# A change to a kernel

A Trainium2 kernel in raw Bass. Each change is traced through the code before it is run; then its result is given, and at the end why.

## The inputs

From the reference program:

~~~python
kernel_name = 'mk_conv_preact_d2_conv_nchw128_r2_985831'
~~~

The reference program's inputs, by name, type and shape:

~~~text
x: float32 [16, 64, 64, 64]
L0_conv_w_in: float32 [128, 64]
L0_conv_b_in: float32 [128]
L0_conv_kg_w1: float32 [128, 128]
L0_conv_kg_b1: float32 [128]
L0_conv_kg_w2: float32 [1152, 128]
L0_conv_kg_b2: float32 [1152]
L0_conv_w_out: float32 [64, 128]
L0_conv_b_out: float32 [64]
L1_conv_w_off: float32 [18, 64, 3, 3]
L1_conv_b_off: float32 [18]
L1_conv_w_mask: float32 [9, 64, 3, 3]
L1_conv_b_mask: float32 [9]
L1_conv_w_def: float32 [64, 64, 3, 3]
L1_conv_w_1x1: float32 [64, 91, 1, 1]
L1_conv_b_1x1: float32 [64]
L1_conv_bn_gamma: float32 [64]
L1_conv_bn_beta: float32 [64]
L1_conv_bn_mean: float32 [64]
L1_conv_bn_var: float32 [64]
~~~

## The kernel

This version passes the check below. Parts that the changes do not touch are left out, as marked.

~~~python
from contextlib import ExitStack
import concourse.bass as bass
from concourse import mybir
F32 = mybir.dt.float32
I32 = mybir.dt.int32
ALU = mybir.AluOpType
ACT = mybir.ActivationFunctionType
B, C, H, W = 16, 64, 64, 64
HID = 2 * C
PIX = H * W
KK = 9
CH = 512
NCH = PIX // CH
# ... lines 14 to 17 left out
TR = H + 1
REC = 2 * C
OM = 41
MROW = 32
EPS = 1e-5
PE_TAPS = 6
CONV_STEPS = KK - PE_TAPS
KERNEL_STEPS = 8
CONV_SUMS = KK * NCH // 2
PAIRS = KK // 2
GROUPS = PAIRS + 1
COPIES = GROUPS + 1
PXC = 2 * KK + KK
GRID_X, GRID_Y = OM, OM + 1
CROW = OM + 2
HATS0 = (3, 4, 7)
HATS = (0, 1, 2, 3, 4, 7)
HG = 7
# ... lines 36 to 58 stand in the diff
PLAN_HAT = ((1, "hat_rows"), (1, "hat_up 0"), (3, "hat_up 1"), (4, "hat_post 0"), (5, "hat_out 0"), (5, "hat_up 2"), (6, "hat_post 1"),
            (7, "hat_out 1"), (7, "hat_up 3"), (8, "hat_post 2"), (KK, "hat_post 3"))
PLAN_NEXT_HAT = ((1, "hat_y"), (3, "hat_part"), (4, "hat_x"), (6, "hat_mask"), (8, "hat_weigh"), (KK, "hat_select"))
def has_hat(q):
    return q < B * NCH and q % NCH in (HATS if q >= NCH else HATS0)
def hats_before(q):
    return sum(has_hat(i) for i in range(q))
def taps_before(q):
    return q * KK - hats_before(q)
def groups_of(q):
    return PAIRS if has_hat(q) else GROUPS
def groups_before(q):
    return q * GROUPS - hats_before(q)
def copies_before(q):
    return q * COPIES - 2 * hats_before(q)
# ... lines 74 to 85 stand in the diff
    return isinstance(n, int) and n == 0
def group(b, g, plan, sample, steps):
    done = 0
    for units, step in plan:
# ... lines 90 to 98 stand in the diff
MEAN, VAR, POOL, UNITS, KERN = 400, 401, 402, 403, 404
MATH_STEPS = 17
IDX_STEP = 11
THROTTLE = {0: 1, 2: 2, 4: 3, 6: 4, 7: 5}
REC_SLOT = 16 * NCH // 2
LAST = (TR * PW - PIX) // 2
FIRST_ROWS = 16
FIRST_GROUPS = ((0, 1), (1, 1), (2, 2), (4, 2), (6, 2))
BY_DVE = (1, 3, 4, 5, 6, 7)
FIRST_SUMS = 2 * KK + (NCH - 2) * CONV_STEPS
REC0 = 1 + len(BY_DVE)
ACT_COPIES = tuple(sum(c not in BY_DVE for c in range(n + 1)) for n in range(NCH))
def build(nc, ins, out):
    table = nc.dram_tensor("patch_table", (2 * TR, PW, REC), F32).ap()
    table_rows = table.rearrange("r x d -> (r x) d")
    x = ins["x"].rearrange("b c h w -> b c (h w)")
    y = out.rearrange("b c h w -> b c (h w)")
    with ExitStack() as ctx:
# ... lines 117 to 156 left out
        xb = sb("xb", [128, 2, PIX])
# ... lines 158 to 172 left out
        stat1 = sb("stat1", [128, NCH, 6])
# ... lines 174 to 204 left out
        yo_ps = ps("yo_ps")
# ... lines 206 to 220 left out
        clip, mished = sem("clip"), sem("mished")
        exp_done, ln_done, tanh_done = sem("exp_done"), sem("ln_done"), sem("tanh_done")
        yo_mm, x1_done, st_done = sem("yo_mm"), sem("x1_done"), sem("st_done")
# ... lines 224 to 229 left out
        px_mm, px_done = sem("px_mm"), sem("px_done")
# ... lines 231 to 236 left out
        hat_chosen, hat_lines, hat_mm, hat_scaled = sem("hat_chosen"), sem("hat_lines"), sem("hat_mm"), sem("hat_scaled")
# ... lines 238 to 257 left out
        def span(c):
            return bass.ds(c * CH, CH)
# ... lines 260 to 274 left out
        def inner(buf, lo, hi, r0, c0):
            return buf[lo:hi, bass.ds(r0, ROWS), c0:c0 + W]
        block = ctx.enter_context(nc.Block())
        @block.sync
        def _(sp):
# ... lines 280 to 283 left out
            def load_x(n, h):
                if not is_first(n):
                    sp.wait_ge(x_in[h], n * 16)
                sp.dma_start(xb[C * h:C * h + C, n % 2, :], x[n, :, :] if isinstance(n, int) else x[bass.ds(n, 1), :, :].rearrange("o c p -> (o c) p")).then_inc(x_in[h], 16)
            def store_last(n):
                sp.wait_ge(last_rec, n + 1)
                dst = table_rows[bass.ds((n % 2) * (TR * PW) + PIX, 2 * LAST), :].rearrange("(t p) d -> p t d", p=LAST)
                sp.dma_start(dst, rec_l.rearrange("p (t d) -> p t d", t=2)).then_inc(last_out, 16)
            def store_chunk(n, c):
                sp.wait_ge(rec_done, n * NCH + (c + 2))
                dst = table_rows[bass.ds((n % 2) * (TR * PW) + c * CH, CH), :].rearrange("(p t) d -> p (t d)", t=TILES)
# ... lines 295 to 302 left out
            def load_hat_image(n):
# ... lines 304 to 308 left out
                for r in range(2 * HI):
                    i, upper = r // 2, r % 2
                    t = HT if r < 2 * HI - 1 else 1
                    row = n % 2 * TR + HG * r
                    src = table[row:row + 2 * t - 1:2, 1:1 + W, :].rearrange("t x d -> x t d")
                    sp.dma_start(hat_image[C * upper:C * upper + C, n % 2, i, 0:t, :], src).then_inc(hat_in, 16)
            def store_out(b, g):
                sp.wait_ge(oc_done, b * NCH + g + 2)
                dst = y[b, :, span(g)] if isinstance(b, int) else y[bass.ds(b, 1), :, span(g)].rearrange("o c p -> (o c) p")
                sp.dma_start(dst, oc[:, :]).then_inc(oc_out, 16)
            sp.dma_start(xb[C:, 0, 0:PIX // 2], x[0, :, 0:PIX // 2]).then_inc(x_first, 16)
            sp.dma_start(xb[C:, 0, PIX // 2:], x[0, :, PIX // 2:]).then_inc(x_in[1], 16)
# ... lines 321 to 372 left out
        def _(pool):
# ... lines 374 to 378 left out
            def image(b):
# ... lines 380 to 382 left out
                for two in range(0, NCH // 2):
                    for i in range(2):
                        q = b * NCH + two * 2 + i
                        pool.wait_ge(ixu_done, q + 1)
                        for k in range(KK - 1 if has_hat(q) else KK):
                            if k in THROTTLE and q > 0:
                                pool.wait_ge(tap_mm, GROUPS + groups_before(q - 1) + min(THROTTLE[k], groups_of(q - 1)))
                            for t in range(TILES):
                                pool.indirect_dma_start(gat[:, k, t * 2 * REC:(t + 1) * 2 * REC], None, table_rows,
                                                        bass.IndirectOffsetOnAxis(ixu[:, i, k, t:t + 1], 0)).then_inc(gathered[k], 16)
# ... lines 393 to 395 left out
        def _(pe):
# ... lines 397 to 401 left out
            def warm_up(columns, times):
                for _ in range(times):
                    pe.matmul(z_ps[:, 0:columns], xb[C:, 0, 0:128], xb[C:, 0, 0:columns], start=True, stop=True)
            def x_mean(n):
                pe.wait_ge(kernel_dve, n * KERNEL_STEPS + 1)
                if n > 1:
                    pe.wait_ge(rec_done, n * NCH + 1)
                pe.matmul(steps_ps(n)[:, MEAN:MEAN + 1], pair2[C:, :], aggr0[C:, 0:1], start=True, stop=True).then_inc(kernel_pe, 1)
            def x_var(n):
                pe.wait_ge(kernel_dve, n * KERNEL_STEPS + 4)
                pe.matmul(steps_ps(n)[:, VAR:VAR + 1], pair2[C:, :], sq0[C:, :], start=True, stop=True).then_inc(kernel_pe, 1)
            def x_norm(n):
                pe.wait_ge(kernel_dve, n * KERNEL_STEPS + 6)
                pe.matmul(steps_ps(n)[:, POOL:POOL + 1], w_in[C:, :], dev0[C:, :], start=True, stop=True).then_inc(kernel_pe, 1)
            def hidden_units(n):
                pe.wait_ge(kernel_act, n * 3 + 2)
                pe.matmul(steps_ps(n)[:, UNITS:UNITS + 1], kg_w1[:, :], pooled[:, :], start=True, stop=True).then_inc(kernel_pe, 1)
            def kernels(n):
                pe.wait_ge(kernel_act, n * 3 + 3)
                for k in range(KK):
                    m = pe.matmul(steps_ps(n)[:, KERN + k:KERN + k + 1], kg_w2[:, k, :], hcx[:, :], start=True, stop=True)
                m.then_inc(kernel_pe, 1)
            def banks_free(n):
                pe.wait_ge(x1_done, n * NCH + 1)
                pe.wait_ge(rec_done, n * NCH + 1)
                pe.wait_ge(px_done, n * NCH + 1)
            def hidden(n, s):
                if s == 0 and n == 1:
                    pe.wait_ge(set_dve, 1)
                elif s == 0 and n > 1:
# ... lines 432 to 439 left out
            def taps(s, j):
                if s == 1 and j == 0:
                    pe.wait_ge(xh_done, NCH + 2)
                if s == 3:
                    pe.wait_ge(mished, j + 1)
# ... lines 445 to 448 left out
            def project(n, s, buf=0):
                for j in range(2):
                    q = n * NCH + s * 2 + j
                    pe.wait_ge(mished, q + 1)
                    if n == 0 and s > 0:
                        pe.wait_ge(x1_done, s * 2 + 1)
                    pe.matmul(project_ps(n, j)[:, :], w_out[:, :], mish[buf][:, j, :], start=True, stop=True).then_inc(yo_mm, 1)
            def group_mean(n):
                pe.wait_ge(gn_dve, n * GN_STEPS + 1)
                pe.matmul(stat_ps(n)[:, 0:1], pair2[:, :], aggr1[:, 0:1], start=True, stop=True).then_inc(gn_pe, 1)
            def group_var(n):
                pe.wait_ge(gn_dve, n * GN_STEPS + 4)
                pe.matmul(stat_ps(n)[:, 1:2], pair2[:, :], sq1[:, :], start=True, stop=True).then_inc(gn_pe, 1)
            def last_row(n):
                pe.wait_ge(np_done, n * 2 + 2)
                for t in range(2):
                    m = pe.transpose(row_ps(n)[0:LAST, (t + 1) * REC:(t + 2) * REC], np_runs[:, PIX + t * LAST:PIX + (t + 1) * LAST], ident[:, :])
                m.then_inc(last_mm, 1)
            def to_table(n, c):
                q = n * NCH + c
                if c == 0:
                    pe.wait_ge(last_rec, n + 1)
                pe.wait_ge(rec_done, q + 1)
                for t in range(TILES):
                    m = pe.transpose(tr_ps[:, t * 128:(t + 1) * 128], np_runs[:, c * CH + t:(c + 1) * CH:TILES], ident[:, :])
                m.then_inc(tr_mm, 1)
            def first_table(c):
# ... lines 476 to 481 left out
                elif c - 2 in BY_DVE:
# ... lines 483 to 489 left out
            def first_offsets(c):
                pe.wait_ge(om_act, c + 2)
                offsets(0, c, 1)
# ... lines 493 to 498 left out
                    for j in range(2):
                        m = pe.matmul(om_ps[C * j:C * j + OM, :], w_om[:, i, :], inner(np1, 0, 128, (s * 2 + j) * ROWS + 2 * (i // 3), i % 3),
                                      start=(i == 0), stop=(i == 5))
                m.then_inc(om_mm, 2)
            def offsets(n, c, j, lo=0, hi=6):
                for i in range(lo, hi):
                    m = pe.matmul((om_ps, yo_ps)[j][0:OM, :], w_om[:, i, :], inner(np1, 0, 128, c * ROWS + 2 * (i // 3), i % 3),
                                  start=(i == 0), stop=(i == 5))
                if hi == 6:
                    m.then_inc(om_mm, 1)
            def pixels_of(n, tile, t, last):
                rows = slice(side(n), side(n) + OM)
                m = pe.matmul(pixel_ps(n)[:, t * PXC:(t + 1) * PXC], cat[rows, tile * 128:(tile + 1) * 128], to_px[rows, :], start=True, stop=True)
                if last:
                    m.then_inc(px_mm, last_tiles[t])
            ups, after_px = [0], []
            last_tiles = {TILES - 1: 1, 2 * TILES - 1: 2}
            def to_pixels(n, s):
                pe.wait_ge(om_done, n * NCH + s * 2 + 2)
                if n > 0 and ups[0]:
                    pe.wait_ge(hat_scaled, ups[0])
                if n > 0:
                    after_px.append(n * NCH + s * 2 + 3)
                for t in range(2 * TILES):
                    pixels_of(n, s * 2 * TILES + t, t, t == 2 * TILES - 1)
            def first_pixels(n, c):
                if c == 0:
                    pe.wait_ge(last_rec, n + 1)
                pe.wait_ge(om_done, n * NCH + c + 1)
                pe.wait_ge(px_done, n * NCH + c + 1)
                for t in range(TILES):
                    pixels_of(n, c * TILES + t, t, t == TILES - 1)
            def transposes(q, p):
                pe.wait_ge(summed, KK + taps_before(q) + min(2 * p + 2, KK))
                pe.wait_ge(tap_done, copies_before(q) + p + 2)
                for t in range(TILES if p < PAIRS else TILES // 2):
                    m = pe.transpose(tap_ps[0][:, t * 128:(t + 1) * 128], pairs[:, p, t, :] if p < PAIRS else single[:, t, :], ident[:, :])
                m.then_inc(tap_mm, 1)
# ... lines 537 to 540 left out
            def product(q, p):
                pe.wait_ge(tap_done, copies_before(q) + p + 3)
                if p == 0:
                    rows = slice(side(q // NCH), side(q // NCH) + OM)
                    to_z(w_cat[rows, :], cat[rows, span(q % NCH)], start=True)
# ... lines 546 to 568 left out
            def hat_y(q):
                h = hats_before(q)
                rows = slice(side(q // NCH), side(q // NCH) + CROW)
                if h == 0:
                    pe.wait_ge(hat_consts, ALL_HAT)
                else:
                    pe.wait_ge(hat_chosen, HI * h)
                pe.wait_ge(px_done, (q // NCH + 1) * NCH + 1)
                pe.matmul(hat_rows_ps[:, :], hat_sel[rows, 0, :], cat[rows, span(q % NCH)], start=True, stop=True).then_inc(hat_spread, 1)
            def hat_x(q):
                h = hats_before(q)
                rows = slice(side(q // NCH), side(q // NCH) + CROW)
                pe.wait_ge(hat_parted, h + 1)
                pe.matmul(hat_rows_ps[:, :], hat_sel[rows, 1, :], cat[rows, span(q % NCH)], start=True, stop=True).then_inc(hat_spread, 1)
            def hat_mask(q):
                h = hats_before(q)
                rows = slice(side(q // NCH), side(q // NCH) + CROW)
                pe.wait_ge(hat_act, 4 * h + 3)
                pe.matmul(hat_rows_ps[:, :], hat_sel[rows, 2, :], cat[rows, span(q % NCH)], start=True, stop=True).then_inc(hat_spread, 1)
            def hat_up(q, t):
# ... lines 589 to 597 left out
                if t % 2 == 0:
                    if after_px:
                        pe.wait_ge(px_done, after_px.pop())
# ... lines 601 to 610 left out
            x_mean(0)
            warm_up(128, 1)
            x_var(0)
            warm_up(128, 1)
            hidden(0, 0)
            x_norm(0)
            hidden(0, 1)
            hidden_units(0)
            kernels(0)
# ... lines 620 to 623 left out
            for s in range(1, NCH // 2):
                for j in range(2):
                    taps(s, j)
                if s > 1:
                    project(0, s - 2, s % 2)
            project(0, 2, 0)
            x_mean(1)
# ... lines 631 to 634 left out
            project(0, NCH // 2 - 1, 1)
            x_var(1)
            x_norm(1)
            group_mean(0)
            group_var(0)
            hidden_units(1)
            first_table(0)
            first_table(1)
            offsets(0, 0, 0, 0, 3)
            first_table(2)
            first_table(3)
            offsets(0, 0, 0, 3, 6)
            first_table(4)
            first_table(5)
            last_row(0)
            first_table(6)
            first_table(7)
            first_pixels(0, 0)
            kernels(1)
            pe.wait_ge(rec_done, ACT_COPIES[NCH - 1] + REC0)
            pe.wait_ge(rec_dve, len(BY_DVE))
            for s in range(NCH // 2):
                hidden(1, s)
# ... lines 658 to 682 stand in the diff
                image(b, True, True)
            image(B - 2, True, False)
            image(B - 1, False, False)
        @block.scalar
        def _(act):
            act.sem_inc(xh_done, 2)
            act.sem_inc(px_done, 1)
            act.sem_inc(tap_done, 2)
            act.sem_inc(zs_done, 1)
            act.sem_inc(rec_done, REC0)
            act.sem_inc(om_act, 2)
            act.wait_ge(weights_in, ALL_WEIGHTS)
            act.wait_ge(consts_set, 3)
            act.activation(bn_tmp[:, :], bn_var, ACT.Sqrt, bias=eps_c[:, :]).then_inc(set_act, 1)
            def x_var(n):
                act.wait_ge(kernel_pe, n * 5 + 2)
                act.activation(std0[:, :], steps_ps(n)[:, VAR:VAR + 1], ACT.Sqrt, bias=eps_c[:, :]).then_inc(kernel_act, 1)
            def x_norm(n):
                act.wait_ge(kernel_pe, n * 5 + 3)
                act.activation(pooled[:, :], steps_ps(n)[:, POOL:POOL + 1], ACT.Identity, bias=b_in).then_inc(kernel_act, 1)
            def hidden_units(n):
                act.wait_ge(kernel_pe, n * 5 + 4)
                act.activation(hcx[:, :], steps_ps(n)[:, UNITS:UNITS + 1], ACT.Relu, bias=kg_b1).then_inc(kernel_act, 1)
            def hidden(n, s):
# ... lines 707 to 711 left out
                if n > 1:
                    if s == 0:
                        act.wait_ge(kernel_dve, n * KERNEL_STEPS + 7)
                    for j in range(2):
                        act.wait_ge(xh_mm, n * NCH + s * 2 + (j + 1))
                        act.activation(n0[C:, j, :], xb[C:, n % 2, span(s * 2 + j)], ACT.Identity, bias=mr0[C:, 2:3],
# ... lines 718 to 722 left out
            def exp(n, s, buf=0):
# ... lines 724 to 737 left out
            def ln(n, s, buf=0):
# ... lines 739 to 746 left out
            def tanh(n, s, buf=0):
# ... lines 748 to 755 left out
            def group_var(n):
                act.wait_ge(gn_pe, n * 2 + 2)
                act.activation(std1[:, :], stat_ps(n)[:, 1:2], ACT.Sqrt, bias=eps_c[:, :]).then_inc(gn_act, 1)
            def normalise(n):
                act.wait_ge(gn_dve, n * GN_STEPS + 6)
                for r0, r1, done in ((0, FIRST_ROWS, np_first), (FIRST_ROWS, H, np_done)) if n == 0 else ((0, H, np_done),):
                    act.activation(np1[C:, r0:r1, 1:1 + W], xb[C:, n % 2, r0 * W:r1 * W].rearrange("p (r w) -> p r w", w=W),
                                   ACT.Identity, bias=nmean1[C:, :], scale=rinv1[C:, :]).then_inc(done, 1)
                if n > 0:
                    act.activation(np1[0:C, 1:1 + H, 1:1 + W], xb[0:C, n % 2, :].rearrange("p (r w) -> p r w", w=W),
                                   ACT.Identity, bias=nmean1[0:C, :], scale=rinv1[0:C, :]).then_inc(np_done, 1)
            def last_row(n):
                act.wait_ge(last_mm, n + 1)
                act.wait_ge(last_out, n * 16 + 16)
                act.wait_ge(rec_out[1], n * (NCH // 2) * 16 + 16)
                act.activation(rec_l.rearrange("p (t c h) -> p t h c", t=2, h=2),
                               row_ps(n)[0:LAST, REC:3 * REC].rearrange("p (t h c) -> p t h c", t=2, h=2), ACT.Copy).then_inc(last_rec, 1)
            def to_table(n, c):
                act.wait_ge(tr_mm, n * NCH + (c + 3))
                if c == 0:
                    act.wait_ge(last_out, n * 16 + 32)
                else:
                    act.wait_ge(rec_out[(c - 1) % 2], (n * (NCH // 2) + (c - 1) // 2) * 16 + 32)
                act.activation(rec[:, :, :].rearrange("p t (c h) -> p t h c", h=2),
                               tr_ps[:, :].rearrange("p (t h c) -> p t h c", t=TILES, h=2), ACT.Copy).then_inc(rec_done, 1)
# ... lines 781 to 784 left out
            def offsets_two(n, s):
                for j in range(2):
                    offsets(n, s * 2 + j, j)
            def offsets(n, c, j):
# ... lines 789 to 792 left out
                offs = cat[side(n):side(n) + MROW, span(c)]
                mask = cat[side(n) + MROW:side(n) + OM, span(c)]
# ... lines 795 to 798 left out
            def to_pixels(n, s):
                q0 = n * NCH + s * 2
                act.wait_ge(px_mm, q0 + 4)
                act.activation(px[:, bass.ds(s * (2 * TILES), 2 * TILES), :],
                               pixel_ps(n)[:, 0:2 * TILES * PXC].rearrange("p (t o) -> p t o", o=PXC), ACT.Copy).then_inc(px_done, 2)
            def first_pixels(n, c):
                q = n * NCH + c
                act.wait_ge(px_mm, q + 3)
                act.activation(px[:, c * TILES:(c + 1) * TILES, :], xh_ps[:, 0:TILES * PXC].rearrange("p (t o) -> p t o", o=PXC), ACT.Copy).then_inc(px_done, 1)
            def indices(q):
                act.activation(ixu[:, bass.ds(q % 2, 1), :, :].rearrange("p o k t -> p (o k t)"),
                               idx[:, bass.ds(q % NCH, 1), :, :].rearrange("p o k t -> p (o k t)"), ACT.Copy).then_inc(ixu_done, 1)
# ... lines 811 to 813 left out
            def next_indices(n):
                act.wait_ge(math, n * 2 * MATH_STEPS + IDX_STEP)
                indices(n * NCH)
            def sample(b, g, lo=0, hi=KK, within=True):
                q = b * NCH + g
                if within and lo == 0 and q > 0:
                    for i, (g0, _) in enumerate(FIRST_GROUPS):
# ... lines 821 to 842 left out
            def hat_rows(q):
# ... lines 844 to 852 left out
            def hat_y(q):
                h = hats_before(q)
                if h == 0:
                    act.wait_ge(hat_consts, ALL_HAT)
                act.wait_ge(hat_spread, 3 * h + 1)
                act.activation(hat_g[:, :], hat_rows_ps[:, :], ACT.Identity, bias=hat_c[:, HI + HT:HI + HT + 1], scale=1.0 / HG).then_inc(hat_act, 1)
                act.wait_ge(hat_act, 4 * h + 1)
                act.activation(hat_g[:, :], hat_g[:, :], ACT.Identity, bias=hat_c[:, HI + HT + 1:HI + HT + 2]).then_inc(hat_act, 1)
            def hat_x(q):
                h = hats_before(q)
                act.wait_ge(hat_spread, 3 * h + 2)
                act.activation(hat_h[:, :], hat_rows_ps[:, :], ACT.Abs, bias=hat_c[:, HI + HT + 2:HI + HT + 3]).then_inc(hat_act, 1)
                act.wait_ge(hat_act, 4 * h + 3)
                act.activation(hat_h[:, :], hat_h[:, :], ACT.Relu, bias=one_c[:, :], scale=-1.0).then_inc(hat_act, 1)
            def sample_end(b, g, lo, hi):
                sample(b, g, lo, hi, False)
            x_var(0)
            act.wait_ge(cleared, 2)
            hidden(0, 0)
            x_norm(0)
            hidden(0, 1)
            hidden_units(0)
            for s in range(2, NCH // 2):
                hidden(0, s)
            for s in range(NCH // 2):
                exp(0, s, s % 2)
                ln(0, s, s % 2)
                tanh(0, s, s % 2)
            x_var(1)
            x_norm(1)
            group_var(0)
            hidden_units(1)
            normalise(0)
            first_table(0)
            act.activation(tanh_c[:, :], half_c[:, :], ACT.Tanh)
            act.wait_ge(set_dve, 2)
            first_table(2)
            offsets(0, 0, 0)
            last_row(0)
            first_pixels(0, 0)
            first_index(0)
            for s in range(NCH // 2):
                hidden(1, s)
            offsets(0, 1, 1)
# ... lines 897 to 918 stand in the diff
                image(b, True, True)
            image(B - 2, True, False)
            image(B - 1, False, False)
        @block.vector
        def _(dve):
            dve.sem_inc(x1_done, 1)
            dve.sem_inc(oc_done, 1)
            dve.sem_inc(conv, 1)
            dve.sem_inc(n0_done, 1)
            dve.sem_inc(summed, KK)
            dve.memset(eps_c[:, :], EPS).then_inc(consts_set, 1)
            dve.memset(half_c[:, :], 0.5).then_inc(consts_set, 1)
            dve.memset(one_c[:, :], 1.0).then_inc(consts_set, 1)
            def hidden(n, s):
                for j in range(2):
                    q = n * NCH + s * 2 + j
                    dve.wait_ge(xh_mm, q + 1)
                    dve.tensor_scalar(n0[C:, j, :], xb[C:, n % 2, span(s * 2 + j)], mr0[C:, 0:1], mr0[C:, 1:2],
                                      ALU.subtract, ALU.mult).then_inc(n0_done, 1)
            def x_stats(n, s):
                if n == 0 and s == 0:
                    dve.wait_ge(x_first, 16)
                elif s == (2 if n == 0 else 0):
                    dve.wait_ge(x_in[1], n * 16 + 16)
                for j in range(2):
                    dve.bn_stats(stat0[C:, bass.ds(s * 2 + j, 1), :].rearrange("p o s -> p (o s)"), xb[C:, n % 2, span(s * 2 + j)]).then_inc(x_stat_done, 1)
            def x_mean(n):
                dve.wait_ge(x_stat_done, n * NCH + NCH)
                dve.bn_aggr(aggr0[C:, :], stat0[C:, :, :].rearrange("p c s -> p (c s)")).then_inc(kernel_dve, 1)
            def x_var(n):
                done = n * KERNEL_STEPS
                dve.wait_ge(kernel_pe, n * 5 + 1)
                dve.tensor_copy(mr0[C:, 0:1], steps_ps(n)[C:, MEAN:MEAN + 1]).then_inc(kernel_dve, 1)
                dve.tensor_tensor(dev0[C:, :], aggr0[C:, 0:1], steps_ps(n)[C:, MEAN:MEAN + 1], ALU.subtract).then_inc(kernel_dve, 1)
                dve.wait_ge(kernel_dve, done + 3)
                dve.scalar_tensor_tensor(sq0[C:, :], dev0[C:, :], dev0[C:, :], aggr0[C:, 1:2], ALU.mult, ALU.add).then_inc(kernel_dve, 1)
            def x_norm(n):
                done = n * KERNEL_STEPS
                dve.wait_ge(kernel_act, n * 3 + 1)
                dve.reciprocal(mr0[C:, 1:2], std0[C:, :]).then_inc(kernel_dve, 1)
                dve.wait_ge(kernel_dve, done + 5)
                dve.tensor_tensor(dev0[C:, :], dev0[C:, :], mr0[C:, 1:2], ALU.mult).then_inc(kernel_dve, 1)
                dve.scalar_tensor_tensor(mr0[C:, 2:3], mr0[C:, 0:1], -1.0, mr0[C:, 1:2], ALU.mult, ALU.mult).then_inc(kernel_dve, 1)
            def kernels(n):
                done = n * KERNEL_STEPS
                dve.wait_ge(kernel_pe, n * 5 + 5)
                dve.tensor_tensor(kb[:, :], steps_ps(n)[:, KERN:KERN + KK], kg_b2[:, :], ALU.add).then_inc(kernel_dve, 1)
                dve.wait_ge(kernel_dve, done + 8)
                if n == 0:
                    for k in range(PE_TAPS):
                        dve.tensor_scalar(diag[:, k, :], ident[:, :], kb[:, k:k + 1], None, ALU.mult).then_inc(diag_done, 1)
# ... lines 970 to 976 left out
                        if k == 0:
                            if j == 0:
                                dve.wait_ge(xh_done, 5)
                            dve.tensor_scalar(acc, src, kb[:, k:k + 1], None, ALU.mult).then_inc(conv, 1)
                            continue
                        if k == first:
                            dve.wait_ge(taps_mm, s * 2 + (j - 1))
                        else:
                            dve.wait_ge(conv, done + 2 * (k - first) + j)
                        dve.scalar_tensor_tensor(acc, src, kb[:, k:k + 1], acc, ALU.mult, ALU.add).then_inc(conv, 1)
                for j in range(2):
                    if s > 1:
                        dve.wait_ge(yo_mm, s * 2 + (j - 1))
                    dve.wait_ge(conv, done + 2 * (KK - first) + j)
                    dve.tensor_scalar(mish[buf][:, j, :], conv_ps[s][j][:, :], 20.0, None, ALU.min).then_inc(clip, 1)
            def convolve(n, s, row):
# ... lines 993 to 999 stand in the diff
                    src = xh[:, s * 2 * ROWS + k // 3:(s + 1) * 2 * ROWS + k // 3, k % 3:k % 3 + W]
                    if k == 0:
                        dve.tensor_scalar(acc, src, kb[:, k:k + 1], None, ALU.mult).then_inc(conv_sum, 1)
                    else:
                        dve.wait_ge(conv_sum, done + k)
                        dve.scalar_tensor_tensor(acc, src, kb[:, k:k + 1], acc, ALU.mult, ALU.add).then_inc(conv_sum, 1)
            def project(n, s, buf=0):
                if n > 0:
                    u = uc[:, :, :].rearrange("p j c -> p (j c)")
                    dve.wait_ge(tanh_done, n * NCH + s * 2 + 2)
                    dve.tensor_tensor(u, u, conv2_ps[:, :], ALU.mult).then_inc(mished, 2)
                    return
                for j in range(2):
                    dve.wait_ge(tanh_done, s * 2 + (j + 1))
                    dve.tensor_tensor(mish[buf][:, j, :], mish[buf][:, j, :], conv_ps[s][j][:, :], ALU.mult).then_inc(mished, 1)
            def residual(n, s):
                if s == 0:
                    dve.wait_ge(x_in[0], n * 16 + 16)
                for j in range(2):
                    q = n * NCH + s * 2 + j
# ... lines 1020 to 1027 stand in the diff
            def group_var(n):
                dve.wait_ge(gn_pe, n * 2 + 1)
                dve.tensor_copy(gmean1[:, :], stat_ps(n)[:, 0:1]).then_inc(gn_dve, 1)
                dve.tensor_tensor(dev1[:, :], aggr1[:, 0:1], stat_ps(n)[:, 0:1], ALU.subtract).then_inc(gn_dve, 1)
                dve.wait_ge(gn_dve, n * GN_STEPS + 3)
                dve.scalar_tensor_tensor(sq1[:, :], dev1[:, :], dev1[:, :], aggr1[:, 1:2], ALU.mult, ALU.add).then_inc(gn_dve, 1)
            def normalise(n):
                dve.wait_ge(gn_act, n + 1)
                dve.reciprocal(rinv1[:, :], std1[:, :]).then_inc(gn_dve, 1)
                dve.wait_ge(gn_dve, n * GN_STEPS + 5)
                dve.scalar_tensor_tensor(nmean1[:, :], gmean1[:, :], -1.0, rinv1[:, :], ALU.mult, ALU.mult).then_inc(gn_dve, 1)
                dve.tensor_copy(rstd1, rinv1[:, :]).then_inc(gn_dve, 1)
                if n > 0:
                    return
                dve.wait_ge(gn_dve, n * GN_STEPS + 7)
                for r0, r1, done in ((0, FIRST_ROWS, np_first), (FIRST_ROWS, H, np_done)):
                    dve.scalar_tensor_tensor(np1[0:C, 1 + r0:1 + r1, 1:1 + W],
                                             xb[0:C, n % 2, r0 * W:r1 * W].rearrange("p (r w) -> p r w", w=W), gmean1[0:C, :],
# ... lines 1046 to 1050 left out
            def points_of(n, part, counter, before, g0, groups):
# ... lines 1052 to 1054 left out
                slots = bass.ds(g0, groups)
                tiles = bass.ds(g0 * TILES, groups * TILES)
                if part == 0:
                    dve.wait_ge(px_done, n * NCH + (g0 + groups + 1))
# ... lines 1059 to 1064 left out
                if part == 1:
# ... lines 1066 to 1071 left out
                    then(11, dve.tensor_scalar(idx[:, slots, :, :].rearrange("p g k t -> p g t k"),
                                               fl[:, tiles, 0:KK].rearrange("p (g t) k -> p g t k", g=groups),
                                               base[:, bass.ds(n, 1)], None, ALU.add))
# ... lines 1075 to 1083 left out
            def points(n, part):
                half = part // 3
                points_of(n, part % 3, math, (n * 2 + half) * MATH_STEPS, half * NCH // 2, NCH // 2)
            def first_points(i):
# ... lines 1088 to 1096 left out
            def sample(b, g, lo=0, hi=KK):
                q = b * NCH + g
                if lo == 0:
                    if g == 0:
                        dve.wait_ge(math, (b + 1) * 2 * MATH_STEPS)
                    dve.tensor_copy(wgt_ps[:, 0:KK * TILES * 4], wgt[:, bass.ds(q % NCH, 1), :, :, :].rearrange("p o k t d -> p (o k t d)")).then_inc(wgt_done, 1)
# ... lines 1103 to 1118 left out
            def hat_part(q):
                dve.wait_ge(hat_act, 4 * hats_before(q) + 2)
                if hats_before(q) > 0:
                    dve.wait_ge(hat_lines, 2 * HT * hats_before(q))
                dve.scalar_tensor_tensor(hat_d[:, :], hat_g[:, :], -float(HG), hat_rows_ps[:, :], ALU.mult, ALU.add).then_inc(hat_parted, 1)
            def hat_weigh(q):
                h = hats_before(q)
                dve.wait_ge(hat_act, 4 * h + 4)
                dve.wait_ge(hat_spread, 3 * h + 3)
                dve.tensor_tensor(hat_rows_ps[:, :], hat_h[:, :], hat_rows_ps[:, :], ALU.mult).then_inc(hat_weighed, 1)
            def hat_select(q):
                h = hats_before(q)
                dve.wait_ge(hat_weighed, h + 1)
                if h > 0:
                    dve.wait_ge(hat_mm, HT * h)
                for i in range(HI):
                    dve.scalar_tensor_tensor(hat_s[:, i, :], hat_g[:, :], hat_c[:, i:i + 1], hat_rows_ps[:, :], ALU.is_equal, ALU.mult).then_inc(hat_chosen, 1)
# ... lines 1136 to 1140 left out
            def finish(b, g):
                q = b * NCH + g
                dve.wait_ge(zs_done, q + 2)
                dve.wait_ge(oc_out, q * 16 + 16)
                dve.tensor_tensor(oc[:, :], zs[:, :], xb[0:C, b % 2, span(g)], ALU.add).then_inc(oc_done, 1)
            for s in range(NCH // 2):
                x_stats(0, s)
            x_mean(0)
            x_var(0)
            x_norm(0)
            for s in range(NCH // 2):
                hidden(0, s)
            kernels(0)
            for s in range(NCH // 2):
                convolve_first(s, s % 2)
                if s > 0:
                    project(0, s - 1, (s - 1) % 2)
                if s > 1:
                    residual(0, s - 2)
                x_stats(1, s)
            x_mean(1)
            residual(0, NCH // 2 - 2)
            project(0, NCH // 2 - 1, 1)
            step = [0]
            chain = set_chain
            def then(inst):
                step[0] += 1
                inst.then_inc(chain, 1)
                dve.wait_ge(chain, step[0])
# ... lines 1170 to 1180 left out
            then(dve.tensor_tensor(bn_shift[:, :], bn_shift[:, :], beta, ALU.add))
            then(dve.tensor_scalar(half_bom[:, :], vec[0:C + OM, 3:4], 0.5, None, ALU.mult))
            dve.sem_inc(set_dve, 1)
            x_var(1)
            residual(0, NCH // 2 - 1)
            x_norm(1)
            dve.wait_ge(border_out, 32)
            group_mean(0)
            group_var(0)
            normalise(0)
            for c in BY_DVE:
                first_table(c)
            first_points(0)
            kernels(1)
            for s in range(NCH // 2):
                hidden(1, s)
# ... lines 1197 to 1220 stand in the diff
            for b in range(0, B - 2):
                image(b, True, True)
            image(B - 2, True, False)
            image(B - 1, False, False)
def kernel(**inputs):
    import numpy as np
    import concourse.bacc as bacc
    from concourse.bass_utils import run_bass_kernel_spmd
    def get(name):
        return np.asarray(inputs[name])
    arrays = {"x": np.ascontiguousarray(get("x"))}
    p = np.arange(128)
    arrays["ident"] = np.eye(128, dtype=np.float32)
    arrays["pair2"] = ((p[:, None] // 2 == p[None, :] // 2) * np.float32(0.5)).astype(np.float32)
    k = np.arange(KK)
    t = np.arange(NT)
# ... lines 1237 to 1299 left out
~~~

## The check

Each version is built for the chip and then run in the instruction-level simulator with its race detector on. The run must end, and the outputs must be finite and agree with the reference within bounds. A version can fail by a data race, a semaphore race, a deadlock, NaN or inf, wrong values, a read of memory that it has not written, or a refusal by the build. The simulator fills memory that was never written with NaN and refuses most reads of bytes that still belong to an earlier tile.

## Change 1, to the kernel above

~~~diff
--- before.py
+++ after.py
@@ -36,23 +36,26 @@
 HT = 4
 HI = 5
 ROUND = 12582912.0
-PLAN_FIRST = ((2, "convolve 0"), (3, "convolve 1"), (5, "convolve 2"), (6, "exp"), (7, "ln"), (8, "tanh"))
-PLAN_BLOCK0 = ((1, "project"), (3, "residual"), (3, "convolve 0"), (4, "convolve 1"), (5, "convolve 2"), (6, "exp"),
-               (7, "ln"), (8, "tanh"), (8, "finish"))
+PLAN_CONV = (
+    ((1, "convolve 0 0"), (2, "convolve 0 1"), (4, "convolve 0 2"), (5, "exp 0"), (6, "ln 0"), (7, "tanh 0"), (8, "project 0")),
+    ((1, "residual 0"), (2, "convolve 1 0"), (4, "convolve 1 1"), (7, "convolve 1 2"), (8, "exp 1"), (8, "finish")),
+    ((1, "ln 1"), (2, "tanh 1"), (3, "project 1"), (5, "residual 1"), (5, "statistics 0"), (6, "convolve 2 0"), (8, "convolve 2 1"), (8, "finish")),
+    ((1, "convolve 2 2"), (2, "exp 2"), (3, "ln 2"), (4, "tanh 2"), (5, "project 2"), (6, "statistics 1"), (7, "residual 2"), (8, "convolve 3 0"),
+     (8, "finish")),
+    ((1, "convolve 3 1"), (2, "convolve 3 2"), (3, "exp 3"), (4, "ln 3"), (4, "statistics 2"), (5, "tanh 3"), (6, "project 3"), (8, "residual 3"),
+     (8, "statistics 3"), (8, "finish"), (KK, "group_mean")),
+)
 PLAN_START = (
-    ((2, "convolve 0"), (3, "convolve 1"), (3, "first_offsets 2"), (5, "first_offsets 3"), (5, "convolve 2"), (6, "first_pixels 1"), (6, "exp"),
-     (6, "first_offsets 4"), (7, "ln"), (7, "first_points 2"), (8, "tanh"), (8, "first_offsets 5"), (KK, "first_pixels 2")),
-    ((1, "project"), (3, "residual"), (3, "convolve 0"), (3, "first_offsets 6"), (4, "convolve 1"), (4, "first_offsets 7"), (5, "first_pixels 3"),
-     (5, "convolve 2"), (6, "exp"), (6, "first_points 3"), (7, "ln"), (8, "tanh"), (8, "finish")),
-    ((1, "project"), (3, "residual"), (3, "convolve 0"), (4, "convolve 1"), (5, "convolve 2"), (6, "exp"), (6, "first_points 4"),
-     (7, "ln"), (8, "tanh"), (8, "finish")),
+    ((3, "first_offsets 2"), (5, "first_offsets 3"), (6, "first_pixels 1"), (6, "first_offsets 4"), (7, "first_points 2"), (8, "first_offsets 5"),
+     (KK, "first_pixels 2")),
+    ((3, "first_offsets 6"), (4, "first_offsets 7"), (5, "first_pixels 3"), (6, "first_points 3")),
+    ((6, "first_points 4"),),
 )
-PLAN_NORM = ((1, "project"), (3, "residual"), (4, "group_mean"), (5, "group_var"), (6, "normalise"), (8, "finish"))
 PLAN_PREPARE = (
-    ((1, "last_row"), (1, "offsets 0"), (2, "to_table 0"), (2, "x_stats 0"), (3, "to_table 1"), (4, "offsets 1"), (4, "to_pixels 0"),
-     (5, "to_table 2"), (5, "x_stats 1"), (6, "to_table 3"), (7, "to_pixels 1"), (8, "to_table 4"), (8, "finish")),
-    ((1, "offsets 2"), (2, "to_table 5"), (2, "points 0"), (3, "offsets 3"), (3, "to_pixels 2"), (4, "points 1"), (4, "to_table 6"),
-     (5, "x_stats 2"), (5, "to_table 7"), (6, "points 2"), (6, "to_pixels 3"), (7, "x_stats 3"), (8, "finish")),
+    ((1, "group_var"), (2, "normalise"), (2, "x_stats 0"), (4, "last_row"), (4, "offsets 0"), (5, "to_table 0"), (5, "x_stats 1"), (6, "to_table 1"),
+     (7, "offsets 1"), (7, "to_table 2"), (8, "to_pixels 0"), (8, "finish"), (KK, "to_table 3")),
+    ((1, "to_table 4"), (1, "offsets 2"), (2, "to_pixels 1"), (3, "to_table 5"), (3, "points 0"), (4, "offsets 3"), (4, "to_table 6"), (5, "points 1"),
+     (5, "to_pixels 2"), (5, "to_table 7"), (5, "x_stats 2"), (6, "points 2"), (7, "to_pixels 3"), (7, "x_stats 3"), (8, "finish")),
     ((1, "x_mean"), (1, "points 3"), (2, "x_var"), (2, "points 4"), (2, "next_indices"), (3, "x_norm"), (3, "points 5"),
      (4, "hidden_units"), (5, "kernel_taps"), (6, "kernels"), (6, "hidden 0"), (7, "hidden 1"), (8, "hidden 2"), (8, "finish"), (KK, "hidden 3")),
 )
@@ -74,12 +77,9 @@
 def by_unit(*plans):
     return tuple(sorted((step for plan in plans for step in plan), key=lambda step: step[0]))
 def plan_of(b, g):
-    if g == 0:
-        plan = PLAN_START[0] if b == 0 else PLAN_FIRST
-    elif g < 4:
-        plan = PLAN_START[g] if b == 0 and g < 3 else PLAN_BLOCK0
-    else:
-        plan = PLAN_NORM if g == 4 else PLAN_PREPARE[g - 5]
+    plan = PLAN_CONV[g] if g < 5 else PLAN_PREPARE[g - 5]
+    if b == 0 and g < len(PLAN_START):
+        plan = by_unit(plan, PLAN_START[g])
     q = b * NCH + g
     return by_unit(plan, PLAN_HAT if has_hat(q) else (), PLAN_NEXT_HAT if has_hat(q + 1) else ())
 def is_first(n):
@@ -90,9 +90,9 @@
         if units > done:
             sample(b, g, done, units)
             done = units
-        name, _, number = step.partition(" ")
+        name, *numbers = step.split()
         if name in steps:
-            steps[name](b, g, int(number or 0))
+            steps[name](b, g, *(int(i) for i in numbers))
     if done < KK:
         sample(b, g, done, KK)
 GN_STEPS = 7
@@ -658,25 +658,25 @@
             offsets(0, 1, 1)
             first_pixels(0, 1)
             def image(b, more, further):
-                steps = {"project": lambda b, g, i: project(b + 1, g - 1),
-                         "group_mean": lambda b, g, i: group_mean(b + 1), "group_var": lambda b, g, i: group_var(b + 1),
-                         "last_row": lambda b, g, i: last_row(b + 1), "to_table": lambda b, g, i: to_table(b + 1, i),
+                steps = {"project": lambda b, g, i: project(b + 1, i),
+                         "group_mean": lambda b, g: group_mean(b + 1), "group_var": lambda b, g: group_var(b + 1),
+                         "last_row": lambda b, g: last_row(b + 1), "to_table": lambda b, g, i: to_table(b + 1, i),
                          "offsets": lambda b, g, i: offsets_two(b + 1, i), "to_pixels": lambda b, g, i: to_pixels(b + 1, i)} if more else {}
                 if b == 0:
                     steps["first_offsets"] = lambda b, g, i: first_offsets(i)
                     steps["first_pixels"] = lambda b, g, i: to_pixels(0, i)
-                steps["hat_y"] = lambda b, g, i: hat_y(b * NCH + g + 1)
-                steps["hat_x"] = lambda b, g, i: hat_x(b * NCH + g + 1)
-                steps["hat_mask"] = lambda b, g, i: hat_mask(b * NCH + g + 1)
+                steps["hat_y"] = lambda b, g: hat_y(b * NCH + g + 1)
+                steps["hat_x"] = lambda b, g: hat_x(b * NCH + g + 1)
+                steps["hat_mask"] = lambda b, g: hat_mask(b * NCH + g + 1)
                 steps["hat_up"] = lambda b, g, i: hat_up(b * NCH + g, i)
                 steps["hat_out"] = lambda b, g, i: hat_out(b * NCH + g, i)
                 if further:
                     steps["hidden"] = lambda b, g, i: hidden(b + 2, i)
-                    steps["x_mean"] = lambda b, g, i: x_mean(b + 2)
-                    steps["x_var"] = lambda b, g, i: x_var(b + 2)
-                    steps["x_norm"] = lambda b, g, i: x_norm(b + 2)
-                    steps["hidden_units"] = lambda b, g, i: hidden_units(b + 2)
-                    steps["kernel_taps"] = lambda b, g, i: kernels(b + 2)
+                    steps["x_mean"] = lambda b, g: x_mean(b + 2)
+                    steps["x_var"] = lambda b, g: x_var(b + 2)
+                    steps["x_norm"] = lambda b, g: x_norm(b + 2)
+                    steps["hidden_units"] = lambda b, g: hidden_units(b + 2)
+                    steps["kernel_taps"] = lambda b, g: kernels(b + 2)
                 for g in range(0, NCH):
                     group(b, g, plan_of(b, g), sample, steps)
             for b in range(0, B - 2):
@@ -897,22 +897,22 @@
             first_pixels(0, 1)
             first_index(1)
             def image(b, more, further):
-                steps = {"exp": lambda b, g, i: exp(b + 1, g), "ln": lambda b, g, i: ln(b + 1, g), "tanh": lambda b, g, i: tanh(b + 1, g),
-                         "group_var": lambda b, g, i: group_var(b + 1), "normalise": lambda b, g, i: normalise(b + 1),
-                         "last_row": lambda b, g, i: last_row(b + 1), "to_table": lambda b, g, i: to_table(b + 1, i),
-                         "next_indices": lambda b, g, i: next_indices(b + 1),
+                steps = {"exp": lambda b, g, i: exp(b + 1, i), "ln": lambda b, g, i: ln(b + 1, i), "tanh": lambda b, g, i: tanh(b + 1, i),
+                         "group_var": lambda b, g: group_var(b + 1), "normalise": lambda b, g: normalise(b + 1),
+                         "last_row": lambda b, g: last_row(b + 1), "to_table": lambda b, g, i: to_table(b + 1, i),
+                         "next_indices": lambda b, g: next_indices(b + 1),
                          "offsets": lambda b, g, i: offsets_two(b + 1, i), "to_pixels": lambda b, g, i: to_pixels(b + 1, i)} if more else {}
                 if b == 0:
                     steps["first_offsets"] = lambda b, g, i: offsets(0, i, i % 2)
                     steps["first_pixels"] = lambda b, g, i: to_pixels(0, i)
-                steps["hat_rows"] = lambda b, g, i: hat_rows(b * NCH + g)
-                steps["hat_y"] = lambda b, g, i: hat_y(b * NCH + g + 1)
-                steps["hat_x"] = lambda b, g, i: hat_x(b * NCH + g + 1)
+                steps["hat_rows"] = lambda b, g: hat_rows(b * NCH + g)
+                steps["hat_y"] = lambda b, g: hat_y(b * NCH + g + 1)
+                steps["hat_x"] = lambda b, g: hat_x(b * NCH + g + 1)
                 if further:
                     steps["hidden"] = lambda b, g, i: hidden(b + 2, i)
-                    steps["x_var"] = lambda b, g, i: x_var(b + 2)
-                    steps["x_norm"] = lambda b, g, i: x_norm(b + 2)
-                    steps["hidden_units"] = lambda b, g, i: hidden_units(b + 2)
+                    steps["x_var"] = lambda b, g: x_var(b + 2)
+                    steps["x_norm"] = lambda b, g: x_norm(b + 2)
+                    steps["hidden_units"] = lambda b, g: hidden_units(b + 2)
                 for g in range(0, NCH):
                     group(b, g, plan_of(b, g), sample_end if g == NCH - 1 else sample, steps)
             for b in range(0, B - 2):
@@ -993,7 +993,7 @@
                 if s == 0 and row == 0:
                     dve.wait_ge(xh_done, n * NCH + (NCH + 2))
                 if s > 0 and row == 0:
-                    dve.wait_ge(mished, n * NCH + s * 2)
+                    dve.wait_ge(x1_done, n * NCH + s * 2 + 1)
                 done = (n - 1) * CONV_SUMS + s * KK
                 acc = conv2_ps[:, :].rearrange("p (r w) -> p r w", r=2 * ROWS)
                 for k in range(3 * row, 3 * row + 3):
@@ -1020,8 +1020,13 @@
                     own = xb[:, n % 2, span(s * 2 + j)]
                     dve.wait_ge(yo_mm, q + 3)
                     dve.scalar_tensor_tensor(own, project_ps(n, j)[:, :], b_out, own, ALU.add, ALU.add).then_inc(x1_done, 1)
+                if n == 0:
+                    statistics(0, s)
+            def statistics(n, s):
+                for j in range(2):
+                    q = n * NCH + s * 2 + j
                     dve.wait_ge(x1_done, q + 2)
-                    dve.bn_stats(stat1[:, bass.ds(s * 2 + j, 1), :].rearrange("p o s -> p (o s)"), own).then_inc(st_done, 1)
+                    dve.bn_stats(stat1[:, bass.ds(s * 2 + j, 1), :].rearrange("p o s -> p (o s)"), xb[:, n % 2, span(s * 2 + j)]).then_inc(st_done, 1)
             def group_mean(n):
                 dve.wait_ge(st_done, n * NCH + NCH)
                 dve.bn_aggr(aggr1[:, :], stat1[:, :, :].rearrange("p c s -> p (c s)")).then_inc(gn_dve, 1)
@@ -1197,24 +1202,24 @@
             first_points(1)
             dve.sem_inc(math, 2 * MATH_STEPS)
             def image(b, more, further):
-                steps = {"convolve": lambda b, g, i: convolve(b + 1, g, i),
-                         "project": lambda b, g, i: project(b + 1, g - 1),
-                         "residual": lambda b, g, i: residual(b + 1, g - 1), "group_mean": lambda b, g, i: group_mean(b + 1),
-                         "group_var": lambda b, g, i: group_var(b + 1), "normalise": lambda b, g, i: normalise(b + 1),
+                steps = {"convolve": lambda b, g, i, row: convolve(b + 1, i, row),
+                         "project": lambda b, g, i: project(b + 1, i),
+                         "residual": lambda b, g, i: residual(b + 1, i), "statistics": lambda b, g, i: statistics(b + 1, i), "group_mean": lambda b, g: group_mean(b + 1),
+                         "group_var": lambda b, g: group_var(b + 1), "normalise": lambda b, g: normalise(b + 1),
                          "points": lambda b, g, i: points(b + 1, i)} if more else {}
                 if further:
                     steps["x_stats"] = lambda b, g, i: x_stats(b + 2, i)
-                    steps["x_mean"] = lambda b, g, i: x_mean(b + 2)
-                    steps["x_var"] = lambda b, g, i: x_var(b + 2)
-                    steps["x_norm"] = lambda b, g, i: x_norm(b + 2)
-                    steps["kernels"] = lambda b, g, i: kernels(b + 2)
+                    steps["x_mean"] = lambda b, g: x_mean(b + 2)
+                    steps["x_var"] = lambda b, g: x_var(b + 2)
+                    steps["x_norm"] = lambda b, g: x_norm(b + 2)
+                    steps["kernels"] = lambda b, g: kernels(b + 2)
                 if b == 0:
                     steps["first_points"] = lambda b, g, i: first_points(i)
-                steps["hat_part"] = lambda b, g, i: hat_part(b * NCH + g + 1)
-                steps["hat_weigh"] = lambda b, g, i: hat_weigh(b * NCH + g + 1)
-                steps["hat_select"] = lambda b, g, i: hat_select(b * NCH + g + 1)
+                steps["hat_part"] = lambda b, g: hat_part(b * NCH + g + 1)
+                steps["hat_weigh"] = lambda b, g: hat_weigh(b * NCH + g + 1)
+                steps["hat_select"] = lambda b, g: hat_select(b * NCH + g + 1)
                 steps["hat_post"] = lambda b, g, i: hat_post(b * NCH + g, i)
-                steps["finish"] = lambda b, g, i: finish(b, g - 1)
+                steps["finish"] = lambda b, g: finish(b, g - 1)
                 for g in range(0, NCH):
                     group(b, g, plan_of(b, g), sample, steps)
                 finish(b, NCH - 1)
~~~

### Trace

1. Hunks in order.
   - Plans: `PLAN_FIRST`, `PLAN_BLOCK0` and `PLAN_NORM` become `PLAN_CONV`. `PLAN_START` keeps only the first-image extras. `PLAN_PREPARE` takes in `group_var` and `normalise` and moves `last_row`, `offsets`, `to_table`, `to_pixels` and `points`.
   - `plan_of` merges by unit; `group` passes any number of integers to a step.
   - PE, ACT and DVE step tables: new lambda arities, and a half index `i` in place of `g` or `g - 1`.
   - `convolve`: its wait goes from `mished` to `x1_done`.
   - `residual`: `bn_stats` is split out into `statistics` (xb, stat1, st_done).

2. Arity. `"convolve 0 1"` splits to name plus 0, 1, and the lambda takes `(b, g, i, row)`. `"finish"`, `"group_mean"`, `"hat_rows"` and `"next_indices"` carry no number and their lambdas take `(b, g)`. `"statistics 3"` and `"project 0"` carry one. Steps without a number never meet a three-argument lambda. The names in `PLAN_HAT` with numbers (`hat_up`, `hat_post`, `hat_out`) keep `i`. Every call fits.

3. Can `convolve` wait on its own future? `x1_done` starts at 1 and gains one per chunk. Before `convolve(n, 1, 0)` the wait is n·8 + 3, which is 1 + 8n + 2, so `residual(n, 0)` must be complete. The plan gives residual 0 in g1 unit 1 and convolve 1 0 at unit 2. Residual 1 is at g2 unit 5 with convolve 2 0 at unit 6. Residual 2 is at g3 unit 7 with convolve 3 0 at unit 8. Each residual comes first on the same queue.

4. Does dropping the `mished` wait lose anything? Residual waits for `yo_mm` q + 3, PE project waits for `mished` q + 1, and `mished` follows DVE's read of `conv2_ps`. The new wait implies the old one, and it also covers the x1 completion that the removed `bn_stats` wait used to supply. `convolve(n, 0)` follows `statistics(n-1, 3)`, which waits for x1_done through the last chunk. This place is ordered.

5. `statistics`: it waits for `x1_done` q + 2, and after chunk q the count is 1 + q + 1. Statistics 0 (g2 unit 5) follows residual 0. Statistics 1 (g3 unit 6) follows residual 1 in g2. Statistics 2 (g4 unit 4) follows residual 2 in g3. Statistics 3 comes right after residual 3 at g4 unit 8. `group_mean` at KK waits for st_done 8n + 8, and all eight have been issued by then. For n = 0, `residual` calls `statistics(0, s)` itself, so the count is not broken.

6. exp, ln, tanh and project: half 1 has exp at g1 unit 8, ln and tanh at g2 units 1 and 2, project at unit 3. DVE project waits for tanh_done 8n + 4. PE project stands at the same place in the plan and needs only that earlier work. Could exp of half 1 overwrite operands that PE project 0 still reads? Exp's own lines are left out, but it takes the convolution, whose first write waited for x1_done and so for `yo_mm`.

7. Normalisation: PE group_mean at g4 KK, then group_var at g5 unit 1, normalise at unit 2, last_row at unit 4. DVE group_var waits for gn_pe 2n + 1, ACT's for 2n + 2, and PE last_row for np_done 2n + 2. All producers stand earlier.

8. Table and stores: ACT `to_table(c)` waits for the store of c − 1, and the order of the stores on SP is left out. Finish(4) now precedes to_table 3 and 4. If SP issues chunks 0 to 4 and then output 4, output 4 waits until g6 unit 1, while finish(5) comes at g6 unit 8. No cycle follows from that order. Where SP issues the load for `x_stats 0` is left out.

9. Pixels: `to_pixels(n, s)` on PE writes the same columns of `pixel_ps(n)` for every s. Its waits are `om_done` and, for n > 0, `hat_scaled`; it has no `px_done` wait. What holds PE's pass s + 1 until ACT has copied pass s?
   - Before the change, after to_pixels 2 (g6 unit 3) ACT does to_table 6 (unit 4). PE's to_table 7 (unit 5) waits for `rec_done` of that copy, then to_pixels 3 comes at unit 6. ACT is a strict FIFO, and the `rec_done` chain puts the read first. The same chain served passes 0 to 1 and 1 to 2.

10. The same with the new plan.
   - Pass 0 at g5 unit 8, ACT to_table 3 at KK. PE to_table 4 at g6 unit 1 waits for that copy, and pass 1 comes at unit 2. Closed.
   - Pass 1 at unit 2, ACT to_table 5 at unit 3. PE to_table 6 at unit 4 waits for it, and pass 2 comes at unit 5. Closed.
   - Pass 2 at unit 5, ACT to_table 7 also at unit 5 after it. PE's own to_table 7 waits only for to_table 6's copy, at unit 4. Pass 3 comes at unit 7, and no to_table 8 exists.

11. Does another wait of PE between units 5 and 7 order it?
   - `om_done` n·8 + 8 comes from offsets 3 at unit 4, before ACT's pass-2 copy.
   - `hat_mask` at unit 6 waits for `hat_act` 4h + 3, the first activation of ACT's hat_x at unit 4, also before.
   - `hat_scaled` belongs to hats no later than g4, since g5 and g6 have none.
   - `transposes(q, 2)`, ready at six taps, waits for `tap_done` +4, which is the start value 2 plus copies 0 and 1. Copy 1 belongs to taps 2 and 3, which are done by unit 4, and so comes before ACT's pass-2 copy.
   - `product(q, 2)` waits for +5, copy 2, which ACT makes after the pixel copy. If PE issues it by unit 7 it closes the gap; if it trails the next transposes, which need eight taps, it comes at unit 8 or later, too late. The body of PE's `sample` is left out.

12. What the access would be: PE's start=True matmuls into `pixel_ps(n)` at pass 3 against ACT's `ACT.Copy` of the same columns from pass 2. The Trainium skill's PSUM page says that a TensorE write against a ScalarE read of one bank and quadrant raises a collision with no arbitration, so only a semaphore can order them.

13. Remaining users: points 0 (g6 unit 3) waits for px_done 8n + 5, met by passes 0 and 1. Points 3 (g7 unit 1) needs 8n + 9, met after pass 3. `after_px` still holds four entries at the next hat_up, and its first pop is the largest. These hold.

14. Weighing: counts, arities and the new `x1_done` wait hold. The weak place is pass 2 to pass 3 of `to_pixels`, where the printed chain through `rec_done` is gone and only a product issued without lag could stand in. A lagging product is the likelier shape, since it spares PE a stall on ACT's copy. The forecast is a data race on `pixel_ps`, with real doubt because PE's `sample` is unseen.

Verdict before the run: it fails with a data race (chance of passing: 42 in 100).

### Result

The version failed with a data race.

~~~text
PsumBankConflict: PSUM bank conflict (core 0): PE WRITE(yo_ps) and the earlier Activation READ(yo_ps) both use PSUM bank 4, partitions 0-31, and nothing orders them: the earlier instruction is Activation instruction #219 and engine PE is only synchronized with Activation instructions through #218.
Prior Instruction I-27543 : ACT Activation out=[dt.float32@px_set+432:[[864, 128], [1, 216]]] in=[dt.float32@yo_ps_set:[[512, 128], [1, 216]], 0, 1, 0] func=ActivationFunctionType.Copy  update:S[px_done]+=2
Current Instruction I-15292 :  PE Matmult wait:S[hat_scaled]>=7 out=[dt.float32@yo_ps_set:[[512, 128], [1, 27]]] in=[dt.float32@to_px_set:[[27, 41], [1, 27]], dt.float32@cat_set+3072:[[4096, 41], [1, 128]]] start_tensor_calc=True stop_tensor_calc=True tile_size=(64, 128) tile_position=(0, 0) 
~~~

## Trying a fix

Steps 11, 12 and 14 found it: the prior activation writes `px` from 432 = 16·27, which is pass 2; the current matmul reads `cat` from 3072 = 24·128, pass 3, with only `hat_scaled` awaited. Every pass in `to_pixels` needs the previous copy's `px_done`, wherever the plan stands.

~~~diff
--- before.py
+++ after.py
@@ -516,4 +516,5 @@
             def to_pixels(n, s):
                 pe.wait_ge(om_done, n * NCH + s * 2 + 2)
+                pe.wait_ge(px_done, n * NCH + s * 2 + 1)
                 if n > 0 and ups[0]:
                     pe.wait_ge(hat_scaled, ups[0])
~~~

`px_done` starts at 1 and gains two per pass, or one for each of the two first chunks, so n·8 + 2s + 1 means all copies before pass s. Each such copy stands earlier in the plan, and PE's to_table 7 already waits for ACT's to_table 6 just before pass 2's copy, so a deadlock is unlikely. The main doubt is a later fault in the moved steps, on left-out lines, that this conflict hid. Chance of passing: 80 in 100.

The patched version passed the check.

The run confirms that one `px_done` wait orders each pass after the copies before it; the patched version was not run on a chip. It cures the fault and keeps the new plans. "Every pass in `to_pixels` needs the previous copy's `px_done`" is too strong: step 10 shows the first two handovers of this plan closed through `rec_done`, where the wait gives up no overlap. Nor is `hat_scaled` the only wait: PE also waits for `om_done` there, as step 11 says, but that count comes before ACT's pass-2 copy. No hunk was tested alone.

## Why change 1 failed

A PE write into a PSUM bank and quadrant that another engine has been reading must be ordered after that read by semaphores, directly or through a chain of waits; this rests on the Trainium skill's PSUM page. Before the change `to_table 7` on PE waited for an ACT copy made after pass 2's pixel copy. On a chip nothing would keep pass 3 from overwriting uncopied values, and a collision mostly gives the reader wrong data. Whether the two overlap in time on a chip was not measured.

The trace in hindsight. The forecast was right. Steps 10 and 11 hold and decided it: the first two handovers are closed, while PE's "own to_table 7 waits only for to_table 6's copy", value 8n + 8 of `rec_done`, which starts image n at 8n + 1.

Step 11 left `product(q, 2)` open because the body of PE's `sample` is left out, and the lag in step 14 was a guess. The result settles that no such wait covers the copy when pass 3 starts. The order of stores in step 8 and exp's operands in step 6 rested on left-out lines. The patched version passes with those places unchanged, so the check found no fault there.

To carry over. When a schedule is rearranged, look for PSUM reuse that was ordered only through an unrelated step's semaphore, and recount for every pass whether the producer's next write still waits for the reader's copy; here only the last of three handovers lost its cover.
